# Windowed attention with local convolution, then top-two expert feed-forward

A Trainium2 kernel in raw Bass, and a series of changes to it. Each change is traced through the code, then its result is given.

Sixteen groups of four 128-token tiles pass through a software pipeline in which each engine runs its own `body(g)` step by step. PE does the matmuls and transposes, the scalar engine the exponentials and many PSUM copies, the vector engine the row maxima, sums and routing arithmetic, and Pool the normalisation and the softmax products. Most buffers have two slots chosen by `g % 2` or `v % 2`, and counted semaphores order each write after the last read of its slot. The attention result is added to `x` to give `x1`; batches of two groups are then normalised again, gated to two of eight experts and ranked by expert pair. Their rows are scattered into `rows_hbm` by indirect DMA, loaded back in blocks of 128, put through the experts and stored.

## The inputs

The reference program's inputs, by name, type and shape:

~~~text
x: float32 [32, 16, 16, 64]
L0_conv_w_q: float32 [1, 1, 64, 256]
L0_conv_w_k: float32 [1, 1, 64, 256]
L0_conv_w_v: float32 [1, 1, 64, 256]
L0_conv_w_local: float32 [3, 3, 256, 256]
L0_conv_b_local: float32 [256]
L0_conv_w_out: float32 [1, 1, 256, 64]
L0_conv_b_out: float32 [64]
L0_ffn_Wg: float32 [64, 8]
L0_ffn_bg: float32 [8]
L0_ffn_W1: float32 [8, 64, 256]
L0_ffn_b1: float32 [8, 256]
L0_ffn_W2: float32 [8, 256, 64]
L0_ffn_b2: float32 [8, 64]
~~~

## The kernel

This version passes the check below. Parts that the changes do not touch are left out, as marked.

~~~python
import itertools
import numpy as np
import concourse.bass as bass
from concourse import mybir
from contextlib import ExitStack
F32 = mybir.dt.float32
F16 = mybir.dt.float16
U32 = mybir.dt.uint32
ACT = mybir.ActivationFunctionType
ALU = mybir.AluOpType
AX = mybir.AxisListType
B, HI, WI, C = 32, 16, 16, 64
HEADS, DK, WSZ = 8, 32, 8
HC = HEADS * DK
E, HID = 8, 256
P = 128
WT = WSZ * WSZ
NT = B * HI * WI // P
TG = 4
NG = NT // TG
GT = TG * P
IG = GT // (HI * WI)
PAIRS = HEADS // 2
TAPS = 9
PADW = WI + 4
PADH = HI + 2
KH = HID // P
BT = 2 * TG
CLS = E * (E - 1) // 2
CAP = NT * P
DYN = NT - 1
BLOCKS = CLS + DYN
NOROW = NT * P
ROW = 2 * C + 4
# ... lines 35 to 37 left out
REC = R_B2 + C // 2
SLOTS = 22
REACH = 6
LANES = 16
GANG = 4
EPS_C, EPS_T = 1e-6, 1e-5
SCALE = DK ** -0.5
XS = 16.0
WS = 16.0
def at(g, per, extra):
    return g * per + extra
def sh(g, d):
    return g + d
def real(g):
    return 0 <= g < NG
def is_step(g, s):
    return g == s
def tile(g, u):
    return sh(g, u // TG), u % TG
def idx(g, per, extra=0):
    return at(g, per, extra)
def wait(eng, sem, value):
    if value > 0:
        eng.wait_ge(sem, value)
def steps(body, first, last):
    for s in range(first, last + 1):
        body(s)
TP = (TAPS + 1) // 2
QT = NT // 4
LOADS = (0, QT // 2, QT, 2 * QT, 3 * QT, NT)
LAST = NG + 3
BATCH = [(2 * b, 2) for b in range(NG // 2)]
NB = len(BATCH)
LATE = NG // 2 - 3
SHARED = NG // 2 - 2
def stats_slot(b):
    return 4 * (BATCH[b][0] + BATCH[b][1] + 1) + 2
STEADY = dict(norm=(1, 2, 3), halves=(4, 5, 6, 7), low=(6, 8), turned=9, xs=10, gate=11, gate_out=11, logits=11, top=(12, 12),
              index=(13, 13), classes=(13, 14), tanh=15, ranks=15, ranks_out=15, weights=16, place=17,
              send=(18, 19, 20, 21, 22, 23, 24, 25))
PLANS = {b: STEADY for b in range(3)}
PLANS[3] = dict(STEADY, send=(18, 19, 20, 20, 21, 21, 22, 22))
PLANS[4] = dict(STEADY, top=(12, 12), index=(12, 12), classes=(13, 13), tanh=14, ranks=14, ranks_out=14, weights=15, place=15,
                send=(16, 16, 17, 17, 18, 18, 18, 18))
PLANS[5] = dict(norm=(2, 2, 3), halves=(4, 4, 5, 5), low=(5, 6), turned=7, xs=7, gate=8, gate_out=8, logits=9, top=(10, 10),
# ... lines 83 to 87 left out
def parts(b, step, g, u):
    slots = PLANS[b].get(step, ())
    return [k for k, slot in enumerate(slots if isinstance(slots, tuple) else (slots,)) if stats_slot(b) + slot == 4 * g + u]
def due(step, g, u):
    return [(b, k) for b in range(NB) for k in parts(b, step, g, u)]
EARLY = 5
FIRST = TG * (BATCH[EARLY][0] + BATCH[EARLY][1]) - CLS
REST = DYN - FIRST
HEAD = 7
TABLE = FIRST + 5
def full_of(j):
    if j < FIRST:
        return j
    return j - CLS if j >= FIRST + CLS else None
def block_of(d):
    return d if d < FIRST else d + CLS
PAIR_OF = list(itertools.combinations(range(E), 2))
def groups(b):
    return range(BATCH[b][0], BATCH[b][0] + BATCH[b][1])
def tiles_of(b):
    return range(TG * BATCH[b][0], TG * (BATCH[b][0] + BATCH[b][1]))
def program(nc, x, w_qk, w_vh, w_v, w_local, b_local, w_out, b_out, wg, bg, w1, b2, w2b1, cst, cst16, rows_hbm, out):
    ctx = ExitStack()
    with ctx:
        def sb(name, shape, dt=F32):
            return ctx.enter_context(nc.sbuf_tensor(name, shape, dt))
        def sem(name):
            return ctx.enter_context(nc.semaphore(name))
        ident = sb("ident", [P, P])
        ident16 = sb("ident16", [P, P], F16)
        sel16 = sb("sel16", [P, 2, P], F16)
        both16 = sb("both16", [P, 2, C], F16)
        cst_sb = sb("cst_sb", [P, 6, CLS])
        seq16 = sb("seq16", [P, 2, P], F16)
        ones32 = sb("ones32", [P, CLS])
        wqkT = sb("wqkT", [DK, HEADS, 3, C])
        wvTh = sb("wvTh", [DK, HEADS, C])
        wvT = sb("wvT", [P, 2, C])
        wloc = sb("wloc", [P, 2, TAPS, HC])
# ... lines 127 to 148 left out
        vc = sb("vc", [P, NT])
        xn = sb("xn", [P, 2, TG, C])
        xc = sb("xc", [P, 2, TG, C])
        hl = sb("hl", [P, 2, TG, 2, C], F16)
        xsp = sb("xsp", [P, 3, IG, PADH, PADW], F16)
        bd = sb("bd", [P, 2, TG * 2, 2, WT])
        bt = sb("bt", [P, 2, TG * 2, P])
        aa = sb("aa", [P, 2, PAIRS, GT])
        sc = sb("sc", [P, 2, HEADS, WT])
        pe_ = sb("pe_", [P, 2, HEADS, WT])
        pn = sb("pn", [P, 2, HEADS * WT])
        pt = sb("pt", [P, 2, PAIRS, P])
        mx = sb("mx", [P, 2, HEADS])
        sm = sb("sm", [P, 2, HEADS])
        rs = sb("rs", [P, 2, HEADS])
        zs = sb("zs", [P, 2, TG, PAIRS, P])
        ys = sb("ys", [P, 2, GT])
        cv32 = ys[:].rearrange("p b t -> p (b t)")[0:C, 0:TAPS * C]
        tmp = sb("tmp", [P, 2, TG, C])
        g32 = tmp[:].rearrange("p b t c -> p (b t c)")
        vp = sb("vp", [P, 4, BT])
# ... lines 170 to 202 left out
        row16 = rowb[:].bitcast(F16)
        x1 = rowb[:, :, C:2 * C]
        def records(flat, first, count):
            return [flat[:, first + k * 2 * REC:first + (k + 1) * 2 * REC].rearrange("p (x r) -> p x r", x=2) for k in range(count)]
        zf = zs[:].rearrange("p b t a c -> p (b t a c)")
        xq = bd[:, :, :, 0]
        xw = bt[:, :, :, 0:C]
        xr = zf[:, 0:SLOTS * ROW].rearrange("p (s r) -> p s r", s=SLOTS)
        xt0 = SLOTS * ROW
        xtt = zf[:, xt0:xt0 + 3 * C].bitcast(F16).rearrange("p (s n) -> p s n", s=3)
        ob = bt[:].rearrange("p b t j -> p (b t j)")[:, 0:LANES * C].rearrange("p (s c) -> p s c", s=LANES)
        af = aa[:].rearrange("p b a t -> p (b a t)")
        hh = af[:, 0:2 * 4 * P].rearrange("p (s q n) -> p s q n", s=2, q=4)
# ... lines 216 to 220 left out
        RING = len(wcur)
        SENT_FROM = RING - 10
        banks = [ctx.enter_context(nc.psum_tensor(f"bank{i}", [P, 512], F32)) for i in range(8)]
# ... lines 224 to 293 left out
        xt2_done = sem("xt2_done")
        xs2_ready = sem("xs2_ready")
        gate_done = sem("gate_done")
        lg_ready = sem("lg_ready")
        route_step = sem("route_step")
        gap_ready = sem("gap_ready")
        tanh_ready = sem("tanh_ready")
        weights_ready = sem("weights_ready")
        class_ready = sem("class_ready")
        rank_done = sem("rank_done")
        rank_ready = sem("rank_ready")
        pos_ready = sem("pos_ready")
        sent = [sem("sent_early"), sem("sent_late")]
# ... lines 307 to 334 left out
        def rt_bank(b):
            return turn[XT] if b < LATE else turn[XSWAP]
        def gate_words(b):
            return rt_bank(b)[:, 0:TG * BATCH[b][1] * 2 * E]
        def rank_words(b):
            return turn[X16][:, 2 * P:2 * P + (TG * BATCH[b][1] + 1) * CLS]
# ... lines 341 to 345 left out
        def half(bank):
            return bank[:, 0:256].bitcast(F16)
        def weights_of(j):
            if full_of(j) is None:
                lo, hi = PAIR_OF[j - FIRST]
                return wrec[:, lo:hi + 1:hi - lo]
            return wcur[full_of(j) % RING]
        def values_of(eng, words, most):
            _, values = nc.values_load_multi_w_load_instructions(
                words, engines=[eng.engine], min_val=0, max_val=most,
                skip_runtime_bounds_check_because="the table is written on the chip from counts that lie in this range")
            return values
        @block.sync
        def _(sp):
            def load_x(k):
                tiles = slice(LOADS[k], LOADS[k + 1])
                sp.dma_start(x_sb[:, tiles, :], x_tiles[:, tiles, :]).then_inc(x_in[k], 16)
# ... lines 363 to 384 left out
            for j in range(BLOCKS):
# ... lines 386 to 402 left out
                start = starts[(d if d is not None and d < FIRST else k if d is None else d - FIRST) % GANG]
                sp.dma_start(xr[:, j % SLOTS], rows_hbm[bass.ds(start, P), :]).then_inc(row_in[j % SLOTS], 16)
        @block.gpsimd
        def _(pool):
            nc.gpsimd.memset(ident[:], 0.0).then_inc(pool_step, 1)
            nc.gpsimd.memset(ones32[:], 1.0).then_inc(ident_ready, 1)
            pool.wait_ge(pool_step, 1)
            nc.gpsimd.affine_select(out=ident[:], in_=ident[:], compare_op=ALU.not_equal, fill=1.0, base=0,
                                    pattern=[[-1, P]], channel_multiplier=1).then_inc(ident_ready, 1)
            pool.wait_ge(ident_ready, 2)
            nc.gpsimd.tensor_copy(ident16[:], ident[:]).then_inc(ident_ready, 1)
            for w in range(2):
                pool.wait_ge(ident_ready, 3 + w)
                nc.gpsimd.tensor_copy(sel16[:, w].rearrange("p (k a c) -> p k a c", k=2, c=WSZ),
                                      ident16[:].rearrange("p (a n c) -> p a n c", n=2, c=WSZ)[:, :, w].unsqueeze(1)
                                      .broadcast_to([P, 2, WSZ, WSZ])).then_inc(ident_ready, 1)
            for k in range(2):
                rows_k = slice(k * C, (k + 1) * C)
                pool.wait_ge(ident_ready, 5 + k)
                nc.gpsimd.tensor_copy(both16[rows_k], ident16[rows_k, rows_k].unsqueeze(1).broadcast_to([C, 2, C])).then_inc(ident_ready, 1)
            pool.wait_ge(ident_ready, 7)
            nc.gpsimd.memset(xsp[:], 0.0).then_inc(zeroed, 1)
            nc.gpsimd.memset(half_pow[:], -0.5).then_inc(rows_set, 1)
            nc.gpsimd.memset(zrow[:, 0:2 * C + 2], 0.0).then_inc(rows_set, 1)
            nc.gpsimd.iota(zrow[:, 2 * C + 2:ROW].bitcast(U32), [[0, 2]], base=NOROW, channel_multiplier=0).then_inc(rows_set, 1)
            nc.gpsimd.iota(rowb[:, :, 2 * C + 2:ROW].bitcast(U32), [[P, NT], [0, 2]], base=0, channel_multiplier=1).then_inc(rows_set, 1)
            def before_normalise(g, u):
                if u == 1:
                    wait(pool, norm_ready, at(g, 1, 0))
                    if is_step(g, 2):
                        pool.wait_ge(rstd_ready, 2)
                    if is_step(g, 4):
                        pool.wait_ge(rstd_ready, 3)
                if u == 2:
                    wait(pool, half_ready, at(g, 2, 1))
                    wait(pool, x16_done, at(g, 1, -1))
                    wait(pool, xswap_done, at(g, 1, -1))
            def normalise(g, u):
                b = g % 2
                def of_tile(a):
                    return a[:, bass.ds(idx(g, TG), TG)].unsqueeze(2).broadcast_to([P, TG, C])
                if u == 1:
                    nc.gpsimd.tensor_tensor(xc[:, b], x_sb[:, bass.ds(idx(g, TG), TG), :], of_tile(mean), ALU.subtract).then_inc(half_ready, 1)
                if u == 2:
                    nc.gpsimd.tensor_tensor(xn[:, b], xc[:, b], of_tile(rstd), ALU.mult).then_inc(xn_ready, 1)
                    nc.gpsimd.tensor_tensor(hl[:, b, :, 0, :], xc[:, b], of_tile(rstd), ALU.mult).then_inc(half_ready, 1)
                if u == 3:
                    wait(pool, xn_ready, at(g, 1, 0))
                    wait(pool, half_ready, at(g, 2, 2))
                    nc.gpsimd.tensor_tensor(hl[:, b, :, 1, :], xn[:, b], hl[:, b, :, 0, :], ALU.subtract).then_inc(norm_ready, 1)
            pool_n = [0]
            def link(ins):
                pool_n[0] += 1
                ins.then_inc(ln2_step, 1)
            def linked():
                pool.wait_ge(ln2_step, pool_n[0])
# ... lines 459 to 491 left out
            def power(b):
                n = TG * BATCH[b][1]
                pool.wait_ge(power_in, b - SHARED + 1)
                nc.gpsimd.tensor_tensor(vs[:, 3, 0:n], vs[:, 2, 0:n], half_pow[:, 0:n], ALU.pow).then_inc(power_out, 1)
            def low_half(g):
                tiles = slice(g * TG, (g + 1) * TG)
                wait(pool, high2_ready, g + 1)
                nc.gpsimd.tensor_tensor(row16[:, tiles, C:2 * C], xn2[:, g % 2], row16[:, tiles, 0:C],
                                        ALU.subtract).then_inc(norm2_ready, 1)
            def send(b, k):
                t = tiles_of(b)[k]
                if k == 0:
                    wait(pool, pos_ready, b + 1)
                    wait(pool, weights_ready, b + 1)
                    wait(pool, norm2_ready, groups(b)[-1] + 1)
                    if b == 0:
                        pool.wait_ge(filled, 16)
                nc.gpsimd.indirect_dma_start(out=rows_hbm, out_offset=bass.IndirectOffsetOnAxis(ap=posu[:, t:t + 1], axis=0),
                                             in_=rowb[:, t], in_offset=None, bounds_check=CLS * CAP - 1,
                                             oob_is_err=False).then_inc(sent[int(b > EARLY)], 16)
            def body(g):
                nn = sh(g, 2)
                for u in range(TG):
                    for b, k in due("norm", g, u):
                        if b < SHARED:
                            token_norm(b, k)
                    for b, k in due("power", g, u):
                        power(b)
                    for b, k in due("low", g, u):
                        if b < LATE:
                            low_half(groups(b)[k])
                    for b, k in due("send", g, u):
                        send(b, k)
                    t, v = tile(g, u)
                    if real(t):
                        if real(nn):
                            before_normalise(nn, u)
                            normalise(nn, u)
                        wait(pool, rs_ready, at(t, TG, v + 1))
                        wait(pool, pt_done, at(t, TG, v - 1))
                        nc.gpsimd.tensor_tensor(pn[:, v % 2, :].rearrange("p (h j) -> p h j", h=HEADS), pe_[:, v % 2],
                                                rs[:, v % 2].unsqueeze(2).broadcast_to([P, HEADS, WT]), ALU.mult).then_inc(pn_ready, 1)
            for u in range(1, TG):
                before_normalise(1, u)
                normalise(1, u)
            steps(body, 0, LAST)
            for j in range(BLOCKS):
                wait(pool, comb_ready, j + 1)
                if full_of(j) is None:
                    k = j - FIRST
                    pool.wait_ge(masked, k + 1)
                    idx_j = oidx[:, k:k + 1]
                else:
# ... lines 545 to 548 left out
            for k in range(LANES):
                pool.wait_ge(stored[k], 16 * len(range(k, BLOCKS, LANES)))
        @block.scalar
        def _(act):
# ... lines 553 to 580 left out
            def second_xs(b):
                n = TG * BATCH[b][1]
                wait(act, xt2_done, b + 1)
                wait(act, gate_done, b)
                nc.scalar.copy(xs2[:, 0:n * P], rt_bank(b)[:].bitcast(F16)[:, 0:n * P]).then_inc(xs2_ready, 1)
            def gate_out(b):
                n = TG * BATCH[b][1]
                wait(act, gate_done, b + 1)
                wait(act, lg_ready, b - 1)
                nc.scalar.copy(gx[:, b % 2, 0:n], gate_words(b).rearrange("p (t k e) -> p t k e", t=n, k=2)).then_inc(gate_out_ready, 1)
            def gate_tanh(b):
                n = TG * BATCH[b][1]
                wait(act, gap_ready, b + 1)
                wait(act, weights_ready, b)
                nc.scalar.activation(th[:, 0:n], gs[:, 2, 0:n], ACT.Tanh, scale=0.5).then_inc(tanh_ready, 1)
            def ranks_out(b):
                n = TG * BATCH[b][1]
                wait(act, rank_done, b + 1)
                wait(act, pos_ready, b)
                nc.scalar.copy(rk[:, 0:n + 1], rank_words(b).rearrange("p (t k) -> p t k", k=CLS)).then_inc(rank_ready, 1)
            def conv_weights_out(u):
                if u == 0:
                    for j in range(2):
                        act.wait_ge(vl_done, j + 1)
                        nc.scalar.copy(vl[:, 2 * j:2 * j + 2], vlb[j][:].rearrange("p (m o) -> p m o", m=2)).then_inc(vl_ready, 1)
                if u == 1:
                    act.wait_ge(vl_done, 3)
                    nc.scalar.copy(vl[0:C, TP - 1], vlb[2][0:C, 0:HC]).then_inc(vl_ready, 1)
                for j in range(2):
                    if u == j + 1:
                        act.wait_ge(vlT_done, j + 1)
                        nc.scalar.copy(vlT[:, 2 * j:2 * j + 2], vltb[j][:].rearrange("p (m a c) -> p m a c", m=2, a=2)).then_inc(vlT_ready, 1)
                if u == 2:
                    act.wait_ge(vlT_done, 3)
                    nc.scalar.copy(vlT[:, TP - 1, :, 0:C], vltb[2][:, 0:2 * C].rearrange("p (a c) -> p a c", a=2)).then_inc(vlT_ready, 1)
                if u == 3:
                    act.wait_ge(cw_done, 1)
                    nc.scalar.mul(cv32[:, 8 * C:], banks[3][0:C, 0:C], WS).then_inc(cw_ready, 1)
                    act.wait_ge(cw_done, 2)
                    nc.scalar.mul(cv32[:, 0:8 * C], banks[4][0:C, :], WS).then_inc(cw_ready, 1)
            def keys_out(nxt, pr):
                wait(act, a_done, at(nxt, PAIRS, pr + 1))
                wait(act, dots_done, at(nxt, TG, -TG))
                dst = aa[:, nxt % 2, pr, :].rearrange("p (n ty c) -> p ty n c", n=2, c=WSZ)
                nc.scalar.mul(dst, turn[a_turn[pr]][:].rearrange("p (ty n c) -> p ty n c", n=2, c=WSZ), 1.0 / WS).then_inc(a_ready, 1)
            def values_out(g, u):
                t, v = tile(g, u - 4)
                if real(t):
                    wait(act, z_done, at(t, TG, v + 1))
                    wait(act, att_done, at(t, 1, -1))
                    nc.scalar.copy(zs[:, t % 2, v], zb[:].rearrange("p (a b) -> p a b", a=PAIRS)).then_inc(z_ready, 1)
            def body(g):
                nxt = sh(g, 1)
                for u in range(TG):
# ... lines 635 to 644 left out
                    if u == 1 and real(nxt):
# ... lines 646 to 650 left out
                        nc.scalar.copy(xsp[:, nxt % 3, :, 1:1 + HI, 2:2 + WI],
                                       src.rearrange("p (m y c) -> p m y c", m=IG, y=HI)).then_inc(xsp_ready, 1)
                    t, v = tile(g, u - 3)
                    if real(t):
                        wait(act, pt_done, at(t, TG, v + 1))
                        wait(act, z_done, at(t, TG, v - 1))
                        nc.scalar.copy(pt[:, v % 2], ptb[:].rearrange("p (a b) -> p a b", a=PAIRS)).then_inc(pt_ready, 1)
                    if u == 1 and real(nxt):
                        for b, k in due("ranks_out", g, u):
                            ranks_out(b)
                    if u == 2 and real(nxt):
                        keys_out(nxt, 0)
                        keys_out(nxt, 1)
                    t, v = tile(g, u)
                    if real(t):
                        wait(act, sub_ready, at(t, TG, v + 1))
                        wait(act, pn_ready, at(t, TG, v - 1))
                        wait(act, sum_ready, at(t, TG, v - 1))
                        nc.scalar.activation(pe_[:, v % 2], sc[:, v % 2], ACT.Exp,
                                             scale=SCALE / XS / XS).then_inc(exp_ready, 1)
                    if is_step(g, 0):
                        conv_weights_out(u)
                    if is_step(g, -1) and u == 3:
                        act.wait_ge(sq_in, 2)
                        nc.scalar.sqrt(vb[:, QT // 2:QT], va[:, QT // 2:QT]).then_inc(sq_done, 1)
# ... lines 676 to 678 left out
                    if is_step(g, 3):
# ... lines 680 to 682 left out
                        if u == 3:
                            nc.scalar.copy(rec16[:, :, 2 * R_B2:2 * REC], b2s).then_inc(w1_high, 1)
                    prv = sh(g, -2)
                    if u == 0 and real(prv):
                        wait(act, att_done, at(prv, 1, 1))
                        wait(act, yt_done, at(prv, 1, -1))
                        nc.scalar.activation(ys[:, prv % 2, :], attb[:], ACT.Identity, scale=1.0 / (XS * WS), bias=ybias[:, 0:1]).then_inc(y_ready, 1)
                    if u == 1 and real(g):
                        wait(act, z_done, at(g, TG, -TG))
# ... lines 692 to 708 left out
            def rows_t(j):
                wait(act, xt3_done, j + 1)
                wait(act, hid_done, 2 * (j - 2))
                nc.scalar.copy(xtt[:, j % 3], half(xtb[j % 2])[:, 0:P]).then_inc(xt3_ready, 1)
# ... lines 713 to 725 left out
        def _(dve):
            n = [0]
            def link(ins):
                n[0] += 1
                ins.then_inc(dve_step, 1)
                dve.wait_ge(dve_step, n[0])
            rn = [0]
            def rstep(ins):
                rn[0] += 1
                ins.then_inc(route_step, 1)
                return rn[0]
            def rlink(ins):
                dve.wait_ge(route_step, rstep(ins))
# ... lines 739 to 758 left out
            def statistics(lo, hi):
                dve.wait_ge(x_in[max(k for k in range(len(x_in)) if LOADS[k] <= lo)], 16)
                for v in range(lo, hi):
                    nc.vector.bn_stats(st[:, v, :], x_sb[:, v, :]).then_inc(stats1_ready, 1)
# ... lines 763 to 765 left out
            rsqrt(1, 0, QT // 2)
            def normalise(g, src, hb):
                b = g % 2
                for v in range(TG):
                    ins = nc.vector.tensor_scalar(xn[:, b, v], src[:, idx(g, TG, v), :], mean[:, bass.ds(idx(g, TG, v), 1)],
                                                  rstd[:, bass.ds(idx(g, TG, v), 1)], ALU.subtract, ALU.mult)
                ins.then_inc(half_ready, 1)
                wait(dve, half_ready, at(g, 2, hb + 1))
                nc.vector.tensor_copy(hl[:, b, :, 0, :], xn[:, b]).then_inc(half_ready, 1)
                wait(dve, half_ready, at(g, 2, hb + 2))
                nc.vector.tensor_tensor(hl[:, b, :, 1, :], xn[:, b], hl[:, b, :, 0, :],
                                        ALU.subtract).then_inc(norm_ready, 1)
            def gate_logits(b):
                n = TG * BATCH[b][1]
                gl = gx[:, b % 2, 0:n]
                wait(dve, gate_out_ready, b + 1)
                rlink(nc.vector.scalar_tensor_tensor(lg[:, 0:n], gl[:, :, 0], 1.0 / (XS * WS),
                                                     bg_sb[:].unsqueeze(1).broadcast_to([P, n, E]), ALU.mult, ALU.add))
                nc.vector.scalar_tensor_tensor(lg[:, 0:n], gl[:, :, 1], 1.0 / (XS * WS), lg[:, 0:n], ALU.mult, ALU.add).then_inc(lg_ready, 1)
            def top_two(b, k):
                wait(dve, lg_ready, b + 1)
                for v in range(k * TG, (k + 1) * TG):
                    ins = nc.vector.max(top[:, v], lg[:, v])
                rstep(ins)
            def top_index(b, k):
                dve.wait_ge(route_step, rn[0])
                for v in range(k * TG, (k + 1) * TG):
                    ins = nc.vector.max_index(topi[:, v], top[:, v], lg[:, v])
                rstep(ins)
            def classes(b, part):
                n = TG * BATCH[b][1]
                low, high = (pair[:, k, 0:n] for k in range(2))
                fall, tied, signed = (gs[:, k, 0:n] for k in range(3))
                c2 = cid[:, 0:n]
                if part == 0:
                    dve.wait_ge(route_step, rn[0])
                    both = topi[:, 0:n, 0:2]
                    rstep(nc.vector.tensor_reduce(low, both, axis=AX.X, op=ALU.min))
                    rstep(nc.vector.tensor_reduce(high, both, axis=AX.X, op=ALU.max))
                    rstep(nc.vector.tensor_tensor(tied, topi[:, 0:n, 0], topi[:, 0:n, 1], ALU.is_gt))
                    rstep(nc.vector.tensor_tensor(fall, top[:, 0:n, 1], top[:, 0:n, 0], ALU.subtract))
                if part == 1:
                    dve.wait_ge(route_step, rn[0])
                    rstep(nc.vector.tensor_tensor(tied, tied, fall, ALU.mult))
                    rlink(nc.vector.scalar_tensor_tensor(c2, low, float(E), high, ALU.mult, ALU.add))
                    wait(dve, tanh_ready, b)
                    nc.vector.scalar_tensor_tensor(signed, tied, 2.0, fall, ALU.mult, ALU.subtract).then_inc(gap_ready, 1)
                    if b == 0:
                        dve.wait_ge(cst_in, 32)
                    wait(dve, rank_done, b)
                    if b > 0 and BATCH[b][1] < BATCH[b - 1][1]:
                        rlink(nc.vector.memset(oh[:, n], 0.0))
                    nc.vector.tensor_tensor(oh[:, 0:n], c2.unsqueeze(2).broadcast_to([P, n, CLS]),
                                            cst_sb[:, 0].unsqueeze(1).broadcast_to([P, n, CLS]), ALU.is_equal).then_inc(class_ready, 1)
            def weights(b):
                n = TG * BATCH[b][1]
                tiles = slice(tiles_of(b)[0], tiles_of(b)[-1] + 1)
                wait(dve, tanh_ready, b + 1)
                rstep(nc.vector.tensor_scalar(rowb[:, tiles, 2 * C], th[:, 0:n], 0.5, 0.5, ALU.mult, ALU.add))
                nc.vector.tensor_scalar(rowb[:, tiles, 2 * C + 1], th[:, 0:n], -0.5, 0.5, ALU.mult, ALU.add).then_inc(weights_ready, 1)
            def positions(b):
                n = TG * BATCH[b][1]
                tiles = slice(tiles_of(b)[0], tiles_of(b)[-1] + 1)
                wait(dve, rank_ready, b + 1)
                if b == 0:
                    rstep(nc.vector.tensor_copy(cnt[:], cst_sb[:, 1]))
                dve.wait_ge(route_step, rn[0])
                rlink(nc.vector.tensor_tensor(pr_[:, 0:n], rk[:, 0:n], cnt[:].unsqueeze(1).broadcast_to([P, n, CLS]), ALU.add))
                rstep(nc.vector.tensor_tensor(cnt[:], cnt[:], rk[:, n], ALU.add))
                rlink(nc.vector.tensor_tensor(pr_[:, 0:n], pr_[:, 0:n], oh[:, 0:n], ALU.mult))
                with nc.allow_low_precision(reason="one term of each sum is not zero, and it is a whole number below 2 ** 24"):
                    nc.vector.tensor_reduce(posu[:, tiles], pr_[:, 0:n], axis=AX.X, op=ALU.add).then_inc(pos_ready, 1)
            def token_norm(b, part):
                n = TG * BATCH[b][1]
                lo, hi = tiles_of(b)[0], tiles_of(b)[-1] + 1
# ... lines 841 to 860 left out
            def plain_halves(b, k):
                wait(dve, ln2_ready, b + 1)
                for t in tiles_of(b)[2 * k:2 * k + 2]:
                    g = t // TG
                    if t % TG == 0:
                        wait(dve, norm2_ready, g - 1)
                    rstep(nc.vector.tensor_scalar(xn2[:, g % 2, t % TG], x1[:, t], rstd[:, t:t + 1], nm[:, t:t + 1], ALU.mult, ALU.add))
            def low_half(g):
                tiles = slice(g * TG, (g + 1) * TG)
                dve.wait_ge(route_step, rn[0])
                wait(dve, norm2_ready, g)
                wait(dve, high2_ready, g + 1)
                nc.vector.tensor_tensor(row16[:, tiles, C:2 * C], xn2[:, g % 2], row16[:, tiles, 0:C],
                                        ALU.subtract).then_inc(norm2_ready, 1)
            base, k0 = cst_sb[:, 1], cst_sb[:, 5]
            jcol = cst_sb[:, 4, 0:1]
            def last_blocks():
                dve.wait_ge(route_step, rn[0])
                nc.vector.scalar_tensor_tensor(lastu[:], cnt[0:1], float(-P), base[0:1], ALU.add, ALU.max).then_inc(last_ready, 1)
            def full_blocks(part):
                count_full(part)
                scan_full(full[:])
                pick_class()
                place_blocks()
                split_full(part)
# ... lines 886 to 896 left out
            def scan_full(f):
                rlink(nc.vector.tensor_tensor_scan(tbl[:, 4], ones32[:], f, 0.0, ALU.mult, ALU.add))
                rlink(nc.vector.tensor_scalar(tbl[:, 5], tbl[:, 4], jcol, None, ALU.is_le))
                rstep(nc.vector.reduce_sum(tcol[:, 0:1], tbl[:, 5], axis=AX.X))
                rlink(nc.vector.tensor_tensor(tbl[:, 6], tbl[:, 5], f, ALU.mult))
                rstep(nc.vector.reduce_sum(tcol[:, 1:2], tbl[:, 6], axis=AX.X))
            def pick_class():
                rlink(nc.vector.tensor_scalar(tbl[:, 7], k0, tcol[:, 0:1], None, ALU.is_equal))
                rlink(nc.vector.tensor_tensor(tbl[:, 5:8], tbl[:, 0:3], tbl[:, 7:8].broadcast_to([P, 3, CLS]), ALU.mult))
                rstep(nc.vector.reduce_sum(tb[:, 0:3], tbl[:, 5:8], axis=AX.X))
# ... lines 907 to 924 left out
            def read_table(part):
                if part == 0:
                    dve.wait_ge(tb_done, 1)
                bank, first, n = (banks[5], 0, FIRST) if part == 0 else (outb[1], 2 * P, REST)
                nc.vector.tensor_copy(tbu[:, part * FIRST:part * FIRST + n], bank[0:3, first:first + n]).then_inc(table_ready, 1)
                dve.wait_ge(table_ready, part + 1)
# ... lines 931 to 946 left out
            def body(g):
                nxt, prv2, nn = sh(g, 1), sh(g, -2), sh(g, 2)
                if is_step(g, -1):
                    dve.wait_ge(wvo_done, 1)
                    nc.vector.tensor_scalar(wvo[:], banks[0][:, 0:PAIRS * C].rearrange("p (a c) -> p a c", a=PAIRS),
                                            WS, None, ALU.mult).then_inc(wvo_ready, 1)
                if is_step(g, 3):
                    dve.wait_ge(ffn_in, 16 * 4)
                    link(nc.vector.tensor_scalar(wg_sb[:], wg_sb[:], WS, None, ALU.mult))
                    link(nc.vector.tensor_copy(wg_hl[:, 0], wg_sb[:]))
                    nc.vector.tensor_tensor(wg_hl[:, 1], wg_sb[:], wg_hl[:, 0], ALU.subtract).then_inc(gatew_ready, 1)
                    nc.vector.memset(oh[:, BT], 0.0).then_inc(gatew_ready, 1)
                for u in range(TG):
                    t, v = tile(g, u)
                    if real(t):
                        src = dots[v % 2][:].rearrange("p (h j) -> p h j", h=HEADS)
                        wait(dve, dots_done, at(t, TG, v + 1))
                        nc.vector.tensor_reduce(mx[:, v % 2], src, axis=AX.X, op=ALU.max).then_inc(mx_ready, 1)
                        wait(dve, mx_ready, at(t, TG, v + 1))
                        wait(dve, exp_ready, at(t, TG, v - 1))
                        nc.vector.tensor_tensor(sc[:, v % 2], src, mx[:, v % 2].unsqueeze(2).broadcast_to([P, HEADS, WT]),
                                                ALU.subtract).then_inc(sub_ready, 1)
                    t, v = tile(g, u - 1)
                    if real(t):
                        wait(dve, exp_ready, at(t, TG, v + 1))
                        nc.vector.reduce_sum(sm[:, v % 2], pe_[:, v % 2], axis=AX.X).then_inc(sum_ready, 1)
                        wait(dve, sum_ready, at(t, TG, v + 1))
                        wait(dve, pn_ready, at(t, TG, v - 1))
                        nc.vector.reciprocal(rs[:, v % 2], sm[:, v % 2]).then_inc(rs_ready, 1)
                    if u == 1 and real(nxt):
                        b = nxt % 2
                        src = turn[XT][:].rearrange("p (t y n c) -> p t y n c", t=TG, y=WSZ, n=2)
                        dst = xq[:, b].rearrange("p (t n) (y c) -> p t y n c", n=2, y=WSZ)
                        wait(dve, xt_done, at(nxt, 1, 1))
                        wait(dve, dots_done, at(nxt, TG, -TG))
                        nc.vector.tensor_copy(dst, src).then_inc(bd_ready, 1)
                    if u == 2 and real(prv2):
                        src = turn[YT][:].rearrange("p (t k c) -> p t k c", t=TG, k=2)
                        b = prv2 % 2
                        wait(dve, yt_done, at(prv2, 1, 1))
                        xs = x_sb[:, bass.ds(idx(prv2, TG), TG), :]
                        xd = x1[:, bass.ds(idx(prv2, TG), TG), :]
                        nc.vector.tensor_tensor(tmp[:, b], src[:, :, 0], xs, ALU.add).then_inc(x1_ready, 1)
                        wait(dve, x1_ready, at(prv2, 2, 1))
                        nc.vector.tensor_tensor(xd, src[:, :, 1], tmp[:, b], ALU.add).then_inc(x1_ready, 1)
                        wait(dve, x1_ready, at(prv2, 2, 2))
                        for v in range(TG):
                            ins = nc.vector.bn_stats(st[:, idx(prv2, TG, v), :], x1[:, idx(prv2, TG, v), :])
                        ins.then_inc(stats2_ready, 1)
                    if is_step(g, 0) and u == 0:
                        link(nc.vector.memset(ybias[:], 0.0))
# ... lines 998 to 1003 left out
                    if is_step(g, 0) and u == 3:
# ... lines 1005 to 1007 left out
                        dve.wait_ge(cv_ready, 1)
                        nc.vector.tensor_tensor(cv[0:C, :, 1, :], cvt, cv[0:C, :, 0, :], ALU.subtract).then_inc(cv_ready, 1)
                    if is_step(g, 3):
                        dve.wait_ge(w1_high, u + 1)
                        nc.vector.scalar_tensor_tensor(rec16[:, 2 * u:2 * u + 2, HID:2 * HID], w1s[:, 2 * u:2 * u + 2], WS,
                                                       rec16[:, 2 * u:2 * u + 2, 0:HID], ALU.mult, ALU.subtract).then_inc(w1_ready, 1)
                        if u == 3:
                            dve.wait_ge(w1_high, 5)
# ... lines 1016 to 1080 left out
            def mask(k):
                j = FIRST + k
                dve.wait_ge(row_in[j % SLOTS], 16 * (j // SLOTS + 1))
                nc.vector.scalar_tensor_tensor(oidx[:, k:k + 1], xr[:, j % SLOTS, 2 * C + 2:2 * C + 3].bitcast(U32), 2 * NOROW - 1,
                                               past[:, k:k + 1], ALU.bitwise_and, ALU.bitwise_or).then_inc(masked, 1)
# ... lines 1086 to 1111 left out
        def _(pe):
            def early_hold(n):
                for _ in range(n):
                    nc.tensor.matmul(banks[2][:, 0:P], ident[:], ident[:], start=True, stop=True)
# ... lines 1116 to 1167 left out
            def do_a(nxt, pr):
                bank = turn[a_turn[pr]]
                rhs = xsp[:, nxt % 3, :, 1:1 + HI, 2:2 + WI]
                for hv, wsp in enumerate((g_hi, g_lo)):
                    last = nc.tensor.matmul(bank[:], wsp[:, pr * P:(pr + 1) * P], rhs, start=(hv == 0), stop=(hv == 1))
                last.then_inc(a_done, 1)
            def window_read(g):
                for b in range(LATE):
                    if 4 * g - 1 <= stats_slot(b) + PLANS[b]["turned"] <= 4 * g + 2:
                        wait(pe, xs2_ready, b + 1)
                    if 4 * g - 1 <= stats_slot(b) + PLANS[b]["gate"] <= 4 * g + 2:
                        wait(pe, gate_out_ready, b + 1)
            def hold(n):
                for _ in range(n):
                    nc.tensor.matmul(banks[1][:], ident16[:], rec16[:, 0:2, 0:HID], start=True, stop=True)
# ... lines 1183 to 1193 left out
            def gate_logits(b, g, u):
# ... lines 1195 to 1203 left out
                last.then_inc(gate_done, 1)
            def ranks(b, g):
                n = TG * BATCH[b][1]
                wait(pe, class_ready, b + 1)
                wait(pe, rank_ready, b)
                wait(pe, a_ready, min(at(sh(g, 1), PAIRS, 0), PAIRS * NG))
                if b == 0:
                    pe.wait_ge(cst_in, 32)
# ... lines 1212 to 1217 left out
            def scores_and_values(g, u):
                t, v = tile(g, u)
                tz, vz = tile(g, u - 4)
                if real(t):
                    if v == 0:
                        wait(pe, a_ready, at(t, PAIRS, PAIRS))
                        wait(pe, bd_ready, at(t, 1, 1))
                    wait(pe, sub_ready, at(t, TG, v - 1))
                if real(tz):
                    wait(pe, pt_ready, at(tz, TG, vz + 1))
                    wait(pe, xw_ready, at(tz, 1, 1))
                    wait(pe, z_ready, at(tz, TG, vz))
                zo = zb[:].rearrange("p (a y n c) -> p a y n c", a=PAIRS, y=WSZ, n=2)
                for w in range(2):
# ... lines 1232 to 1240 left out
                if real(t):
                    scored.then_inc(dots_done, 1)
                if real(tz):
                    valued.then_inc(z_done, 1)
# ... lines 1245 to 1273 left out
            def body(g):
                nxt, prv, prv2 = sh(g, 1), sh(g, -1), sh(g, -2)
                for u in range(TG):
# ... lines 1277 to 1293 left out
                    if u == 1:
# ... lines 1295 to 1305 left out
                        if real(nxt):
# ... lines 1307 to 1310 left out
                            nc.tensor.matmul(turn[XT][:], both16[:].rearrange("p k c -> p (k c)"), xsp[:, nxt % 3, :, 1:1 + HI, 2:2 + WI],
                                             start=True, stop=True).then_inc(xt_done, 1)
                        for b, k in due("ranks", g, u):
                            if b < 4:
                                wait(pe, xsp_ready, at(nxt, 1, 1))
                                ranks(b, g)
                    if u == 2:
# ... lines 1318 to 1326 left out
                        if real(prv2):
                            if real(nxt):
                                wait(pe, bd_ready, at(nxt, 1, 1))
                            else:
                                wait(pe, bd_ready, NG)
                                wait(pe, x1_ready, at(prv2, 2, 0))
                            window_read(g)
                            wait(pe, y_ready, at(prv2, 1, 1))
                            for k in range(TG):
                                last = nc.tensor.transpose(turn[YT][:, k * P:(k + 1) * P], ys[:, prv2 % 2, k * P:(k + 1) * P], ident[:])
                            last.then_inc(yt_done, 1)
                            if is_step(prv2, NG - 1):
                                pe.wait_ge(sub_ready, NT)
                                pe.wait_ge(w1_ready, TG)
                                hold(8)
                    if u in (2, 3) and real(prv):
                        taps(prv, 3 * u - 3, 3 * u)
                    if is_step(g, -1) and u == 3:
                        pe.wait_ge(rows_in, 16 * 3)
                        nc.tensor.transpose(ptb[:, 0:3], rows[:], ident[0:3, 0:3]).then_inc(cols_done, 1)
                    if is_step(g, 0):
                        if u == 0:
# ... lines 1349 to 1373 left out
            def rows_t(j):
                wait(pe, row_in[j % SLOTS], 16 * (j // SLOTS + 1))
                wait(pe, xt3_ready, j - 1)
                nc.tensor.transpose(half(xtb[j % 2])[:, 0:P], xr[:, j % SLOTS, 0:C].bitcast(F16), ident16[:]).then_inc(xt3_done, 1)
# ... lines 1378 to 1415 left out
_INS = ['L0_conv_w_local', 'L0_conv_b_local', 'L0_conv_w_out',
        'L0_conv_b_out', 'L0_ffn_Wg', 'L0_ffn_bg', 'L0_ffn_W1']
def kernel(**inputs):
# ... lines 1419 to 1441 left out
    for name, a in laid.items():
        a = np.ascontiguousarray(a)
        arrays[f"in_{name}"] = a
        args.append(nc.dram_tensor(f"in_{name}", a.shape, mybir.dt.from_np(a.dtype), kind="ExternalInput").ap())
    args.append(nc.dram_tensor("rows_hbm", ((CLS + 1) * CAP, ROW), F32, kind="Internal").ap())
    args.append(nc.dram_tensor("out", (B * HI * WI, C), F32, kind="ExternalOutput").ap())
# ... lines 1448 to 1451 left out
~~~

## The check

Each version is built for the chip and then run in the instruction-level simulator with its race detector on. The run must end, and the outputs must be finite and agree with the reference within bounds. A version can fail by a data race (a PSUM bank conflict among them), a semaphore race, a deadlock, NaN or inf, wrong values, a read of memory that it has not written, or a refusal by the build. The simulator fills memory that was never written with NaN and refuses most reads of bytes that still belong to an earlier tile.

## Change 1, to the kernel above

~~~diff
--- before.py
+++ after.py
@@ -117,6 +117,7 @@
         ident16 = sb("ident16", [P, P], F16)
         sel16 = sb("sel16", [P, 2, P], F16)
         both16 = sb("both16", [P, 2, C], F16)
+        halves32 = sb("halves32", [P, C])
         cst_sb = sb("cst_sb", [P, 6, CLS])
         seq16 = sb("seq16", [P, 2, P], F16)
         ones32 = sb("ones32", [P, CLS])
@@ -420,7 +421,11 @@
                 rows_k = slice(k * C, (k + 1) * C)
                 pool.wait_ge(ident_ready, 5 + k)
                 nc.gpsimd.tensor_copy(both16[rows_k], ident16[rows_k, rows_k].unsqueeze(1).broadcast_to([C, 2, C])).then_inc(ident_ready, 1)
-            pool.wait_ge(ident_ready, 7)
+            for k in range(2):
+                rows_k = slice(k * C, (k + 1) * C)
+                pool.wait_ge(ident_ready, 7 + k)
+                nc.gpsimd.tensor_copy(halves32[rows_k], ident[rows_k, rows_k]).then_inc(ident_ready, 1)
+            pool.wait_ge(ident_ready, 9)
             nc.gpsimd.memset(xsp[:], 0.0).then_inc(zeroed, 1)
             nc.gpsimd.memset(half_pow[:], -0.5).then_inc(rows_set, 1)
             nc.gpsimd.memset(zrow[:, 0:2 * C + 2], 0.0).then_inc(rows_set, 1)
@@ -659,6 +664,10 @@
                         for b, k in due("ranks_out", g, u):
                             ranks_out(b)
                     if u == 2 and real(nxt):
+                        wait(act, xt_done, at(nxt, 1, 1))
+                        wait(act, dots_done, at(nxt, TG, -TG))
+                        nc.scalar.copy(xq[:, nxt % 2].rearrange("p (t n) (y c) -> p t y n c", n=2, y=WSZ),
+                                       turn[XT][:].rearrange("p (t y n c) -> p t y n c", t=TG, y=WSZ, n=2)).then_inc(bd_ready, 1)
                         keys_out(nxt, 0)
                         keys_out(nxt, 1)
                     t, v = tile(g, u)
@@ -973,22 +982,10 @@
                         wait(dve, sum_ready, at(t, TG, v + 1))
                         wait(dve, pn_ready, at(t, TG, v - 1))
                         nc.vector.reciprocal(rs[:, v % 2], sm[:, v % 2]).then_inc(rs_ready, 1)
-                    if u == 1 and real(nxt):
-                        b = nxt % 2
-                        src = turn[XT][:].rearrange("p (t y n c) -> p t y n c", t=TG, y=WSZ, n=2)
-                        dst = xq[:, b].rearrange("p (t n) (y c) -> p t y n c", n=2, y=WSZ)
-                        wait(dve, xt_done, at(nxt, 1, 1))
-                        wait(dve, dots_done, at(nxt, TG, -TG))
-                        nc.vector.tensor_copy(dst, src).then_inc(bd_ready, 1)
                     if u == 2 and real(prv2):
-                        src = turn[YT][:].rearrange("p (t k c) -> p t k c", t=TG, k=2)
-                        b = prv2 % 2
                         wait(dve, yt_done, at(prv2, 1, 1))
-                        xs = x_sb[:, bass.ds(idx(prv2, TG), TG), :]
-                        xd = x1[:, bass.ds(idx(prv2, TG), TG), :]
-                        nc.vector.tensor_tensor(tmp[:, b], src[:, :, 0], xs, ALU.add).then_inc(x1_ready, 1)
-                        wait(dve, x1_ready, at(prv2, 2, 1))
-                        nc.vector.tensor_tensor(xd, src[:, :, 1], tmp[:, b], ALU.add).then_inc(x1_ready, 1)
+                        nc.vector.tensor_tensor(x1[:, bass.ds(idx(prv2, TG), TG), :], turn[YT][:, 0:TG * C].rearrange("p (t c) -> p t c", t=TG),
+                                                x_sb[:, bass.ds(idx(prv2, TG), TG), :], ALU.add).then_inc(x1_ready, 2)
                         wait(dve, x1_ready, at(prv2, 2, 2))
                         for v in range(TG):
                             ins = nc.vector.bn_stats(st[:, idx(prv2, TG, v), :], x1[:, idx(prv2, TG, v), :])
@@ -1222,6 +1219,8 @@
                     if v == 0:
                         wait(pe, a_ready, at(t, PAIRS, PAIRS))
                         wait(pe, bd_ready, at(t, 1, 1))
+                        if is_step(t, 0):
+                            pe.wait_ge(wvo_ready, 1)
                     wait(pe, sub_ready, at(t, TG, v - 1))
                 if real(tz):
                     wait(pe, pt_ready, at(tz, TG, vz + 1))
@@ -1332,8 +1331,11 @@
                                 wait(pe, x1_ready, at(prv2, 2, 0))
                             window_read(g)
                             wait(pe, y_ready, at(prv2, 1, 1))
+                            if is_step(prv2, 0):
+                                pe.wait_ge(ident_ready, 9)
                             for k in range(TG):
-                                last = nc.tensor.transpose(turn[YT][:, k * P:(k + 1) * P], ys[:, prv2 % 2, k * P:(k + 1) * P], ident[:])
+                                last = nc.tensor.matmul(turn[YT][:, k * C:(k + 1) * C], ys[:, prv2 % 2, k * P:(k + 1) * P], halves32[:],
+                                                        start=True, stop=True)
                             last.then_inc(yt_done, 1)
                             if is_step(prv2, NG - 1):
                                 pe.wait_ge(sub_ready, NT)
~~~

The change moves the copy of `turn[XT]` into `xq` to the scalar engine, and replaces the four transposes and two adds that form `x1` by matmuls against a new `halves32` and one add. Two things are to be checked: whether `bd_ready` still orders every access that the vector engine's copy ordered, and whether `x1_ready`, raised by 2, gives each of its waiters a finished `x1`.

The scalar engine's copy raises `bd_ready` once for each real `nxt`, after `xt_done` reaches nxt+1 and `dots_done` reaches 4·nxt−4, which ends group nxt−2, the last reader of slot `nxt % 2`. The PE waits for t+1 and nxt+1 are met by the copy itself. The vector engine's copy also stood behind two PSUM reads of its own stream. One is step −1's read of `banks[0]` into `wvo`; `pe.wait_ge(wvo_ready, 1)` now precedes the first scores. The other is the read of `turn[YT]` in step g−1; the scores of tile 1 wait for `sub_ready` at 4g, raised after the vector engine's own wait on `x1_ready`.

Each matmul sums `ys` rows c and 64+c through two stacked identities into 64 columns, so the four fill 4·64 = 256. `halves32` takes `ident_ready` from 7 to 9, and PE waits for 9 at group 0. The single add moves `x1_ready` from 2n to 2n+2, so the waits `at(prv2, 2, 2)` and `at(prv2, 2, 0)` count finished adds only.

Verdict: it passes the check.

Result: the version passed the check.

## Change 2, to the kernel above

~~~diff
--- before.py
+++ after.py
@@ -69,11 +69,12 @@
 BATCH = [(2 * b, 2) for b in range(NG // 2)]
 NB = len(BATCH)
 LATE = NG // 2 - 3
+ASIDE = 4
 SHARED = NG // 2 - 2
 def stats_slot(b):
     return 4 * (BATCH[b][0] + BATCH[b][1] + 1) + 2
 STEADY = dict(norm=(1, 2, 3), halves=(4, 5, 6, 7), low=(6, 8), turned=9, xs=10, gate=11, gate_out=11, logits=11, top=(12, 12),
-              index=(13, 13), classes=(13, 14), tanh=15, ranks=15, ranks_out=15, weights=16, place=17,
+              index=(13, 13), classes=(13, 14), gaps=14, tanh=16, ranks=15, ranks_out=15, weights=17, place=17, counts=18,
               send=(18, 19, 20, 21, 22, 23, 24, 25))
 PLANS = {b: STEADY for b in range(3)}
 PLANS[3] = dict(STEADY, send=(18, 19, 20, 20, 21, 21, 22, 22))
@@ -297,6 +298,9 @@
         lg_ready = sem("lg_ready")
         route_step = sem("route_step")
         gap_ready = sem("gap_ready")
+        pairs_ready = sem("pairs_ready")
+        counts_used = sem("counts_used")
+        counts_ready = sem("counts_ready")
         tanh_ready = sem("tanh_ready")
         weights_ready = sem("weights_ready")
         class_ready = sem("class_ready")
@@ -498,6 +502,23 @@
                 wait(pool, high2_ready, g + 1)
                 nc.gpsimd.tensor_tensor(row16[:, tiles, C:2 * C], xn2[:, g % 2], row16[:, tiles, 0:C],
                                         ALU.subtract).then_inc(norm2_ready, 1)
+            def gaps(b):
+                n = TG * BATCH[b][1]
+                fall, tied, signed = (gs[:, k, 0:n] for k in range(3))
+                wait(pool, pairs_ready, b + 1)
+                wait(pool, tanh_ready, b)
+                link(nc.gpsimd.tensor_tensor(fall, top[:, 0:n, 1], top[:, 0:n, 0], ALU.subtract))
+                linked()
+                link(nc.gpsimd.tensor_tensor(tied, tied, fall, ALU.mult))
+                linked()
+                link(nc.gpsimd.tensor_tensor(fall, tied, fall, ALU.subtract))
+                linked()
+                nc.gpsimd.tensor_tensor(signed, tied, fall, ALU.add).then_inc(gap_ready, 1)
+            def counts(b):
+                n = TG * BATCH[b][1]
+                wait(pool, counts_used, b + 1)
+                wait(pool, counts_ready, b)
+                nc.gpsimd.tensor_tensor(cnt[:], cnt[:], rk[:, n], ALU.add).then_inc(counts_ready, 1)
             def send(b, k):
                 t = tiles_of(b)[k]
                 if k == 0:
@@ -520,6 +541,12 @@
                     for b, k in due("low", g, u):
                         if b < LATE:
                             low_half(groups(b)[k])
+                    for b, k in due("gaps", g, u):
+                        if b < ASIDE:
+                            gaps(b)
+                    for b, k in due("counts", g, u):
+                        if b < ASIDE:
+                            counts(b)
                     for b, k in due("send", g, u):
                         send(b, k)
                     t, v = tile(g, u)
@@ -597,6 +624,7 @@
                 n = TG * BATCH[b][1]
                 wait(act, rank_done, b + 1)
                 wait(act, pos_ready, b)
+                wait(act, counts_ready, min(b, ASIDE))
                 nc.scalar.copy(rk[:, 0:n + 1], rank_words(b).rearrange("p (t k) -> p t k", k=CLS)).then_inc(rank_ready, 1)
             def conv_weights_out(u):
                 if u == 0:
@@ -784,6 +812,7 @@
                 nc.vector.scalar_tensor_tensor(lg[:, 0:n], gl[:, :, 1], 1.0 / (XS * WS), lg[:, 0:n], ALU.mult, ALU.add).then_inc(lg_ready, 1)
             def top_two(b, k):
                 wait(dve, lg_ready, b + 1)
+                wait(dve, gap_ready, min(b, ASIDE))
                 for v in range(k * TG, (k + 1) * TG):
                     ins = nc.vector.max(top[:, v], lg[:, v])
                 rstep(ins)
@@ -801,15 +830,19 @@
                     dve.wait_ge(route_step, rn[0])
                     both = topi[:, 0:n, 0:2]
                     rstep(nc.vector.tensor_reduce(low, both, axis=AX.X, op=ALU.min))
-                    rstep(nc.vector.tensor_reduce(high, both, axis=AX.X, op=ALU.max))
                     rstep(nc.vector.tensor_tensor(tied, topi[:, 0:n, 0], topi[:, 0:n, 1], ALU.is_gt))
-                    rstep(nc.vector.tensor_tensor(fall, top[:, 0:n, 1], top[:, 0:n, 0], ALU.subtract))
+                    if b >= ASIDE:
+                        rstep(nc.vector.tensor_tensor(fall, top[:, 0:n, 1], top[:, 0:n, 0], ALU.subtract))
+                    nc.vector.tensor_reduce(high, both, axis=AX.X, op=ALU.max).then_inc(pairs_ready, 1)
                 if part == 1:
                     dve.wait_ge(route_step, rn[0])
-                    rstep(nc.vector.tensor_tensor(tied, tied, fall, ALU.mult))
+                    wait(dve, pairs_ready, b + 1)
+                    if b >= ASIDE:
+                        rstep(nc.vector.tensor_tensor(tied, tied, fall, ALU.mult))
                     rlink(nc.vector.scalar_tensor_tensor(c2, low, float(E), high, ALU.mult, ALU.add))
-                    wait(dve, tanh_ready, b)
-                    nc.vector.scalar_tensor_tensor(signed, tied, 2.0, fall, ALU.mult, ALU.subtract).then_inc(gap_ready, 1)
+                    if b >= ASIDE:
+                        wait(dve, tanh_ready, b)
+                        nc.vector.scalar_tensor_tensor(signed, tied, 2.0, fall, ALU.mult, ALU.subtract).then_inc(gap_ready, 1)
                     if b == 0:
                         dve.wait_ge(cst_in, 32)
                     wait(dve, rank_done, b)
@@ -830,8 +863,14 @@
                 if b == 0:
                     rstep(nc.vector.tensor_copy(cnt[:], cst_sb[:, 1]))
                 dve.wait_ge(route_step, rn[0])
-                rlink(nc.vector.tensor_tensor(pr_[:, 0:n], rk[:, 0:n], cnt[:].unsqueeze(1).broadcast_to([P, n, CLS]), ALU.add))
-                rstep(nc.vector.tensor_tensor(cnt[:], cnt[:], rk[:, n], ALU.add))
+                wait(dve, counts_ready, min(b, ASIDE))
+                added = nc.vector.tensor_tensor(pr_[:, 0:n], rk[:, 0:n], cnt[:].unsqueeze(1).broadcast_to([P, n, CLS]), ALU.add)
+                if b < ASIDE:
+                    added.then_inc(counts_used, 1)
+                    wait(dve, counts_used, b + 1)
+                else:
+                    rlink(added)
+                    rstep(nc.vector.tensor_tensor(cnt[:], cnt[:], rk[:, n], ALU.add))
                 rlink(nc.vector.tensor_tensor(pr_[:, 0:n], pr_[:, 0:n], oh[:, 0:n], ALU.mult))
                 with nc.allow_low_precision(reason="one term of each sum is not zero, and it is a whole number below 2 ** 24"):
                     nc.vector.tensor_reduce(posu[:, tiles], pr_[:, 0:n], axis=AX.X, op=ALU.add).then_inc(pos_ready, 1)
~~~

The change moves the gap arithmetic and the update of `cnt` to the Pool engine for batches below `ASIDE`, with three new semaphores and later slots for `tanh` and `weights`. Two things are to be checked: whether `pairs_ready` and `gap_ready` order all accesses to `top` and `gs` across both engines, and whether `counts_used` and `counts_ready` order every read and write of `cnt` and `rk`.

`pairs_ready` rises with the last instruction of `classes` part 0, behind the writes of `top` and `tied` on a queue that the Trainium skill's PSUM page calls strict FIFO. Pool's `gaps(b)` waits for b+1. Before the vector engine rewrites either, `top_two` waits for `gap_ready` at `min(b, ASIDE)`, so batch b−1's reads on Pool are over; at b = 4 the count 4 covers all of Pool's batches. `signed` is read by batch b's tanh behind `gap_ready` at b+1, and its next writer, batch b+1's on either engine, waits for `tanh_ready` at b+1. The value is tied + (tied − fall), the former 2·tied − fall.

`added` reads `cnt` and `rk`, then raises `counts_used`; Pool updates `cnt` only at b+1, which also places it behind `rank_ready`. The next `positions` and the next copy into `rk` both wait for `counts_ready` at `min(b, ASIDE)`. `counts_used` and `counts_ready` each rise four times, for batches 0 to 3, and no wait on them asks for more than 4.

Verdict: it passes the check.

Result: the version passed the check.

## Change 3, on top of change 2

~~~diff
--- before.py
+++ after.py
@@ -542,11 +542,9 @@
                         if b < LATE:
                             low_half(groups(b)[k])
                     for b, k in due("gaps", g, u):
-                        if b < ASIDE:
-                            gaps(b)
+                        gaps(b)
                     for b, k in due("counts", g, u):
-                        if b < ASIDE:
-                            counts(b)
+                        counts(b)
                     for b, k in due("send", g, u):
                         send(b, k)
                     t, v = tile(g, u)
~~~

The change removes the `b < ASIDE` tests around the Pool engine's calls of `gaps(b)` and `counts(b)`. Two things are to be checked: whether the entries of `PLANS` make `due("gaps", g, u)` and `due("counts", g, u)` yield only batches whose `gs` and `cnt` work the vector engine leaves to Pool, and whether `counts_used` reaches every value that `counts` waits for.

`due` runs over all eight batches, and `PLANS[4] = dict(STEADY, ...)` replaces neither `gaps=14` nor `counts=18`. `stats_slot(4)` is 4·11+2 = 46, so Pool now calls `gaps(4)` at slot 60. `ASIDE` is 4, so the vector engine does batch 4's `fall`, `tied` and `signed` itself, with both parts of `classes` at slot 59. This is over before Pool's slot 60, because Pool's product of tile 59 waited for `rs_ready` at 60, which the vector engine raises in its own slot 60. The vector engine has then raised `gap_ready` to 5. That releases the scalar engine's tanh of batch 4, planned for slot 60, which reads `gs[:, 2]`. Pool's `gaps(4)` waits for `pairs_ready` at 5 and `tanh_ready` at 4. Four tanh counts cover batches 0 to 3; batch 4's own read makes the fifth. Pool's last add writes `signed`, `gs[:, 2]`, with nothing ordering it against that read, and from a `tied` multiplied by `fall` twice.

The second place is faulty too. `counts_used` rises only under `if b < ASIDE`, four times, while `counts(4)` waits for 5 and would stop Pool. It stands at slot 64, behind `gaps(4)` in Pool's stream, so the unordered write to `gs` is met first.

Verdict: it fails with a data race.

Result: the version failed with a data race.

~~~text
RaceCondition: Single-core race (core 0)
WRITE(gs) without proper synchronization with prior op READ(gs) which is Activation instruction #385, but this WRITE is only synchronized with Activation instructions through #376.
Prior Instruction I-3186 : ACT Activation wait:S[weights_ready]>=4 out=[dt.float32@th_set:[[8, 128], [1, 8]]] in=[dt.float32@gs_set+16:[[24, 128], [1, 8]], 0, 0.5, 0] func=ActivationFunctionType.Tanh  update:S[tanh_ready]++1
Current Instruction I-1562 :  PL TensorTensor wait:S[ln2_step]>=87 out=[dt.float32@gs_set+16:[[24, 128], [1, 8]]] in=[dt.float32@gs_set+8:[[24, 128], [1, 8]], dt.float32@gs_set:[[24, 128], [1, 8]]] op=AluOpType.add  update:S[gap_ready]++1
~~~
